# A change to a kernel

A Trainium2 kernel in raw Bass. Each change is traced through the code before it is run; then its result is given, and at the end why.

## The inputs

From the reference program:

~~~python
kernel_name = 'mk_gnn_ffn_d1_gnn_r16_01e7d6'
~~~

The reference program's inputs, by name, type and shape:

~~~text
x: float32 [625, 512]
src: int32 [10625]
dst: int32 [10625]
L0_gnn_eps: float32 []
L0_gnn_W1: float32 [512, 1024]
L0_gnn_b1: float32 [1024]
L0_gnn_g1: float32 [1024]
L0_gnn_be1: float32 [1024]
L0_gnn_W2: float32 [1024, 512]
L0_gnn_b2: float32 [512]
L0_gnn_g2: float32 [512]
L0_gnn_be2: float32 [512]
L0_ffn_Wr: float32 [512, 64]
L0_ffn_sWg: float32 [2, 512, 512]
L0_ffn_sWu: float32 [2, 512, 512]
L0_ffn_sWd: float32 [2, 512, 512]
L0_ffn_Wg: float32 [64, 512, 512]
L0_ffn_Wu: float32 [64, 512, 512]
L0_ffn_Wd: float32 [64, 512, 512]
~~~

## The kernel

This version passes the check below. Parts that the changes do not touch are left out, as marked.

~~~python
import concourse.bass as bass
from concourse import mybir
from contextlib import ExitStack
f32 = mybir.dt.float32
f32r = mybir.dt.float32r
bf16 = mybir.dt.bfloat16
i16 = mybir.dt.int16
i32 = mybir.dt.int32
u32 = mybir.dt.uint32
ALU = mybir.AluOpType
ACT = mybir.ActivationFunctionType
AX = mybir.AxisListType
def gnn_moe_kernel(nc, x_in, src_in, dst_in, eps_in, W1, b1, g1, be1, W2, b2, g2, be2,
                   Wr, sWg, sWu, sWd, Wg, Wu, Wd, out):
    N, D = x_in.shape
    NE = src_in.shape[0]
    H = W1.shape[1]
    E = Wg.shape[0]
    NS = sWg.shape[0]
    TOPK = 6
    EPS = 1e-5
    P = 125
    T = N // P
    C = NE // P
    assert N == T * P and NE == C * P and D == 512 and H == 2 * D and E == 64
    KD = D // 128
    KH = H // 128
    U = 11
    CP = -(-C // U) * U
    HALF = 313
    NP = 2 * HALF
    PART = (HALF, N - HALF)
    BIG, SMALL = 64, 32
    CAP = BIG + SMALL
    AW = D // 2
    HW = AW + D // 4
# ... lines 37 to 42 left out
    AHEAD = 4
    FIXED = 6
    NBIG = 22
    CAPS = [CAP] * NBIG + [BIG] * (E - NBIG)
    PRE = 5 * 16
    NGU = 2 * KD
    NPIECE = NGU + T
    ctx = ExitStack()
    with ctx:
        base = [-(-nc.sbuf_base // 64) * 64]
        def region(size):
            at = base[0]
# ... lines 55 to 64 left out
            def place(self, name, shape, dt):
                n = mybir.dt.size(dt)
                for s in shape[1:]:
                    n *= s
                t = nc.alloc_sbuf_tensor_at(name, shape, dt, offset=self.at)
                self.at += -(-n // 32) * 32
                assert self.at <= self.end, (name, self.at - self.end)
                return t
# ... lines 73 to 76 left out
        rAT = Region(T * N * 4)
# ... lines 78 to 82 left out
        ident = m("ident", [128, 128], f32)
# ... lines 84 to 88 left out
        before = m("before", [P, P], bf16)
# ... lines 90 to 92 left out
        pidx = m("pidx", [128, 1], f32)
# ... lines 94 to 101 left out
        after = m("after", [C, 1], f32)
# ... lines 103 to 109 left out
        st6 = m("st6", [128, T, 6], f32)
        mv = m("mv", [128, T, 2], f32)
# ... lines 112 to 119 left out
        order = m("order", [1, E], i32)
# ... lines 121 to 125 left out
        padcol = m("padcol", [128, 1], f32)
        wr_f = m("wr_f", [128, KD, E], f32)
        iotaAB = m("iotaAB", [128, 2, 128], f32)
        x_sb = rX.place("x_sb", [P, T, D], f32)
        h0 = rH0.place("h0", [P, T, D], f32)
        rH0.rewind()
        xn = rH0.place("xn", [P, T, D], f32)
# ... lines 133 to 136 left out
        rAT.rewind()
        zb = rAT.place("zb", [128, 2, NP], f32)
        rAT.rewind()
        z2 = rAT.place("z2", [128, KD, NP], f32)
        lg = rAT.place("lg", [P, T, E + 2], f32)
        top8 = rAT.place("top8", [P, T, 8], f32)
# ... lines 143 to 148 stand in the diff
        rAT.rewind()
        sums = [rAT.place("sum0", [P, T, D], f32)]
        src_i = rHT.place("src_i", [C, P], i32)
        dstf = rHT.place("dstf", [C, P], f32)
        srcf = rHT.place("srcf", [C, P], f32)
        zrows = rHT.place("zrows", [P, D], f32)
        dst_i = rHT.place("dst_i", [C, P], i32)
        rHT.rewind()
        hT = rHT.place("hT", [128, KD, NP], f32)
        rHT.rewind()
        xnT = rHT.place("xnT", [128, KD, N], f32)
# ... lines 160 to 172 left out
        perm = rWin.place("perm", [E, E], f32)
# ... lines 174 to 177 left out
        orderB = rWin.place("orderB", [128, E], f32)
# ... lines 179 to 182 left out
        sw = [rOh.place(f"sw{i}", [128, KD, 512], f32) for i in range(3)]
        ring += w1 + w2 + [ring_x]
        onehot = [rOh.place("onehot0", [P, T, 2, 128], bf16), rRt.place("onehot1", [P, T, 2, 128], bf16)]
        gate = rRt.place("gate", [P, T, E], f32)
        slotv = rRt.place("slotv", [P, T, E], f32)
        maskb = rRt.place("maskb", [P, T, E], bf16)
        gid = rRt.place("gid", [P, T, E, 5], bf16)
        idx_sb = rRt.place("idx_sb", [CAP, E], i32)
        gates = rRt.place("gates", [128, E, 2], f32)
        pad = rRt.place("pad", [CAP, E], f32)
        cntb = rRt.place("cntb", [128, E], f32)
        idv = rRt.place("idv", [128, 2], f32)
# ... lines 195 to 200 left out
        ps = ctx.enter_context(nc.psum_tensor("ps", [128, 8, 512], f32))
        x_tab = nc.dram_tensor("x_tab", [TAB, D], f32, kind="Internal").ap()
        out_tab = [nc.dram_tensor(f"out_tab{i}", [TAB, D], f32, kind="Internal").ap() for i in range(2)]
        def sem(name):
            return ctx.enter_context(nc.semaphore(name))
        s_edges, s_x, s_vec, s_eps, s_wr = (sem(n) for n in
                                            ("edges_in", "x_in", "vectors_in", "eps_in", "router_in"))
        s_w1 = [sem(f"w1_in{i}") for i in range(2)]
        s_w2 = [sem(f"w2_in{i}") for i in range(2)]
        s_sw = [sem(f"shared_in{i}") for i in range(3)]
        s_ring = [sem(f"ring_in{i}") for i in range(NR)]
        s_pre = sem("prefilled")
        s_cst = sem("constants")
        s_v = sem("vector_step")
        s_a = sem("scalar_step")
        s_edgef, s_edgeT, s_bnd, s_bndT, s_bmx, s_bmxT, s_brow = (sem(n) for n in (
            "edges_float", "edges_T", "bounds", "bounds_T", "bounds_max", "bounds_row_T", "block_rows"))
        s_vecT, s_oh, s_win, s_adj, s_atc, s_at, s_h0 = (sem(n) for n in (
            "vectors_T", "onehot_src", "windows", "adjacency", "aT_copied", "aT_ready", "h0_ready"))
        s_ac, s_aT = sem("A_copied"), sem("A_transposed")
        s_agg, s_hT, s_hpad = (sem(n) for n in ("aggregated", "hT_ready", "hT_padded"))
        s_var, s_root = sem("variance"), sem("root")
        s_z, s_zc, s_sc, s_r = (sem(n) for n in ("z_product", "z_copied", "bn_scale", "relu_done"))
        s_h2T, s_x1 = sem("h2_T"), sem("x1_piece")
        s_xn, s_xnp, s_xnT = sem("xn_tile"), sem("xn_T"), sem("xnT_ready")
        s_xtab, s_lg, s_lgc = sem("x_tab_out"), sem("logits"), sem("logits_copied")
# ... lines 227 to 232 stand in the diff
        s_lv = sem("extra_step")
        s_acc = sem("base_sum")
        s_sg, s_su, s_sd = sem("shared_gate"), sem("shared_up"), sem("shared_down")
        s_ssilu, s_smul, s_sy = sem("shared_silu"), sem("shared_h"), sem("shared_added")
        s_g, s_u, s_th, s_d, s_tx = (sem(n) for n in ("gate_product", "up_product", "h_T", "down_product", "x_T"))
        s_silu, s_mul, s_hc, s_y = (sem(n) for n in ("silu_done", "h_done", "hT_copied", "y_ready"))
        s_xg = [sem(f"x_gathered{i}") for i in range(NX)]
        s_xc = sem("xT_copied")
        s_go = sem("indirect_let_through")
        s_scat = [sem(f"y_added{i}") for i in range(2)]
        s_sum0 = sem("sums0_in")
        s_sum1 = [sem(f"sums1_in{t}") for t in range(T)]
        s_fin0, s_fin, s_out = sem("out_tile_half"), sem("out_tile"), sem("out_done")
# ... lines 246 to 263 left out
        WIDE = [HW if c > BIG else AW for c in CAPS]
        GAP = 2
        units = [(e, n) for e in range(NS) for n in range(NPIECE)]
# ... lines 267 to 270 left out
        def _(sp):
            sp.dma_start(dst_i[:], dst_in.rearrange("(c p) -> c p", p=P)).then_inc(s_edges, 16)
            sp.dma_start(src_i[:], src_in.rearrange("(c p) -> c p", p=P)).then_inc(s_edges, 16)
            sp.dma_start(x_sb[:], x_in.rearrange("(t p) d -> p t d", p=P)).then_inc(s_x, 16)
# ... lines 275 to 279 left out
            for r in range(3):
                sp.dma_start(sw[r][:], shared[r][0]).then_inc(s_sw[r], 16)
            done = (s_g, s_u, s_d)
            number = {j: j for j in range(FIXED)}
            for i, (r, j) in enumerate(items):
                if i == 8:
                    sp.wait_ge(s_z, KH)
                if i == 10:
                    sp.wait_ge(s_z, KH + KD)
# ... lines 289 to 292 left out
                if i >= NR:
                    r0, j0 = items[i - NR]
                    sp.wait_ge(done[r0], j0 + 1)
# ... lines 296 to 308 left out
            sp.wait_ge(s_sy, NS * T)
            sp.wait_ge(s_scat[0], total * 16 + 8 * E)
            sp.dma_start(sums[0][:], out_tab[0][0:N, :].rearrange("(t p) d -> p t d", p=P)).then_inc(s_sum0, 16)
# ... lines 312 to 314 left out
            for t in range(T):
                sp.wait_ge(s_fin, t + 1)
                sp.dma_start(out[t * P:(t + 1) * P, :], x_sb[:, t, :]).then_inc(s_out, 16)
            sp.wait_ge(s_out, 16 * T)
        @block.gpsimd
        def _(pool):
            g = nc.gpsimd
            g.iota(iota16[:], pattern=[[1, N]], base=0, channel_multiplier=0).then_inc(s_cst, 1)
            g.memset(ident[:], 0.0).then_inc(s_cst, 1)
# ... lines 324 to 327 left out
            g.iota(pidx[:], pattern=[[0, 1]], base=0, channel_multiplier=1, **imp).then_inc(s_cst, 1)
# ... lines 329 to 333 left out
            g.dma_start(x_tab[DUMMY:TAB, :], zrows[0:CAP, :]).then_inc(s_pre, 16)
            for tab in out_tab:
                g.dma_start(tab[0:N, :].rearrange("(t p) d -> p t d", p=P),
                            zrows[:].unsqueeze(1).broadcast_to([P, T, D])).then_inc(s_pre, 16)
                g.dma_start(tab[DUMMY:TAB, :], zrows[0:CAP, :]).then_inc(s_pre, 16)
# ... lines 339 to 348 left out
            g.iota(padcol[:], pattern=[[0, 1]], base=DUMMY, channel_multiplier=1, **imp).then_inc(s_cst, 1)
            g.iota(gid[:, :, :, 0], pattern=[[128, T], [0, E]], base=0, channel_multiplier=0, **imp).then_inc(s_cst, 1)
            g.iota(gid[:, :, :, 1], pattern=[[P - 128, T], [0, E]], base=0, channel_multiplier=1, **imp).then_inc(s_cst, 1)
            pool.wait_ge(s_xn, T)
            g.dma_start(x_tab[0:N, :].rearrange("(t p) d -> p t d", p=P), xn[:]).then_inc(s_xtab, 16)
            pool.wait_ge(s_pre, PRE)
            pool.wait_ge(s_xtab, 16)
            def gather(j):
                pool.wait_ge(s_idx, j + 1)
# ... lines 358 to 395 left out
        def _(act):
            sc = nc.scalar
            at = 0
# ... lines 399 to 403 left out
            def a_copy(b):
# ... lines 405 to 410 left out
                sc.activation(ablk[:, 0:4 * P], ps[0:P, q, 0:4 * P], ACT.Copy).then_inc(s_ac, 1)
                sc.activation(ablk[:, 4 * P:N], ps[0:P, q + 1, 0:P], ACT.Copy).then_inc(s_ac, 1)
            def at_copy(b):
# ... lines 414 to 416 left out
                sc.activation(aT[b % 2][:, 0:4, :], ps[0:P, 4, 0:4 * P].rearrange("p (s n) -> p s n", s=4),
                              ACT.Copy).then_inc(s_atc, 1)
                sc.activation(aT[b % 2][:, 4, :], ps[0:P, 7, 0:P], ACT.Copy).then_inc(s_atc, 1)
            def agg_copy(b):
                act.wait_ge(s_agg, b + 1)
                sc.activation(hT[:, :, b * P:(b + 1) * P],
                              ps[:, 5, 0:KD * P].rearrange("p (k n) -> p k n", k=KD), ACT.Copy).then_inc(s_hT, 1)
            a_copy(0)
            for b in range(1, T):
                a_copy(b)
                at_copy(b - 1)
                if b == 1:
                    act.wait_ge(s_var, 1)
                    sc.activation(vroot[0:P, :], veps[0:P, :], ACT.Sqrt).then_inc(s_root, 1)
# ... lines 431 to 435 left out
            def z_copy(i, dst, bias):
                act.wait_ge(s_z, i + 1)
                q = 2 * (i % 2)
                sc.activation(dst.rearrange("p (h n) -> p h n", h=2), ps[:, q:q + 2, 0:HALF], ACT.Identity,
                              bias=vcols[:, bias:bias + 1]).then_inc(s_zc, 1)
# ... lines 441 to 444 left out
            for f in range(KH):
                act.wait_ge(s_var, 2 + f)
                sc.activation(vroot[:, 0:1], veps[:, 0:1], ACT.Sqrt).then_inc(s_root, 1)
# ... lines 448 to 454 left out
            act.wait_ge(s_sc, KH)
            z_copy(KH, z2[:, 0, :], 3 * KH)
            for d in range(KD):
                i = KH + d
                act.wait_ge(s_var, 2 + i)
                sc.activation(vroot[:, 0:1], veps[:, 0:1], ACT.Sqrt).then_inc(s_root, 1)
# ... lines 461 to 465 left out
            act.wait_ge(s_var, 2 + KH + KD)
            sc.activation(vroot[0:P, :], veps[0:P, :], ACT.Sqrt).then_inc(s_root, 1)
            def xn_copy(t):
                act.wait_ge(s_xnp, t + 1)
                sc.activation(xnT[:, :, t * P:(t + 1) * P],
                              ps[:, t % 2, 0:KD * P].rearrange("p (k n) -> p k n", k=KD), ACT.Copy).then_inc(s_xnT, 1)
            def lg_copy(t):
                act.wait_ge(s_lg, t + 1)
                sc.activation(lg[:, t, 0:E], ps[0:P, 2 + t, 0:E], ACT.Copy).then_inc(s_lgc, 1)
# ... lines 475 to 480 left out
            sc.activation(gate[:], gate[:], ACT.Exp).then_inc(s_exp, 1)
            def shared_silu(i):
                e, f, h = i // NGU, i % NGU // 2, i % 2
                act.wait_ge(s_sg, i + 1)
# ... lines 485 to 488 left out
                if i == NGU:
                    act.wait_ge(s_sd, T)
                sc.activation(hsT[:, f, h * HALF:h * HALF + PART[h]], ps[:, 5, 0:PART[h]],
                              ACT.Silu).then_inc(s_ssilu, 1)
            def unit(e, n):
                if n < NGU:
                    shared_silu(e * NGU + n)
                if e + 1 < NS:
                    if n == NGU - 1:
                        act.dma_start(sw[0][:], shared[0][e + 1]).then_inc(s_sw[0], 16)
                    if n == NGU:
                        act.wait_ge(s_su, NGU * (e + 1))
                        act.dma_start(sw[1][:], shared[1][e + 1]).then_inc(s_sw[1], 16)
                    if n == NPIECE - 1:
                        act.wait_ge(s_sd, T * (e + 1))
                        act.dma_start(sw[2][:], shared[2][e + 1]).then_inc(s_sw[2], 16)
            def x_copy(j, h, rows):
# ... lines 506 to 508 left out
                sc.activation(xT[h][:, :, 0:rows], ps[:, 4, 0:KD * rows].rearrange("p (k n) -> p k n", k=KD),
                              ACT.Copy).then_inc(s_xc, 1)
            def silu(j, h, wide):
# ... lines 512 to 514 left out
                sc.activation(hs[h][:, 0:wide], ps[:, 0, 0:wide], ACT.Silu).then_inc(s_silu, 1)
            def h_copy(j, wide):
                act.wait_ge(s_th, j + 1)
                sc.activation(hTj[:, 0:wide], ps[:, 2, 0:wide], ACT.Copy).then_inc(s_hc, 1)
            def y_copy(j, h, added, rows):
# ... lines 520 to 522 left out
                sc.activation(ysb[h][0:BIG, 0:AW], ps[0:BIG, 3, 0:AW], ACT.Copy)
                last = sc.activation(ysb[h][0:BIG, AW:D], ps[BIG:128, 3, 0:AW], ACT.Copy)
                if rows > BIG:
                    for q in range(4):
                        last = sc.activation(ysb[h][BIG:CAP, q * 128:(q + 1) * 128],
                                             ps[q * SMALL:(q + 1) * SMALL, 3, AW:HW], ACT.Copy)
# ... lines 529 to 542 stand in the diff
                    x_copy(j + 1, (j + 1) % 2, CAPS[j + 1])
                if j in unit_at:
                    unit(*unit_at[j])
                if j >= 1:
                    y_copy(j - 1, (j - 1) % 2, (j - 1) // 2, CAPS[j - 1])
            h_copy(E - 1, WIDE[E - 1])
# ... lines 549 to 558 left out
        def _(dve):
            v = nc.vector
            n_v = [0]
            def link(ins):
                n_v[0] += 1
                ins.then_inc(s_v, 1)
                dve.wait_ge(s_v, n_v[0])
# ... lines 566 to 580 left out
            v.tensor_scalar(bounds[:, 0:T], touch[:], fromend[:], None, ALU.mult).then_inc(s_bnd, 1)
            v.tensor_scalar(bounds[:, T:2 * T], touch[:], after[:], None, ALU.mult).then_inc(s_bnd, 1)
# ... lines 583 to 591 left out
            v.tensor_reduce(bmax[:], ps[0:2 * T, 7, 0:C], axis=AX.X, op=ALU.max).then_inc(s_bmx, 1)
# ... lines 593 to 624 left out
            def windows(b):
                lo = dve.value_load(brow_i[0:1, b:b + 1], min_val=0, max_val=C - 1)
# ... lines 627 to 629 left out
                with dve.Fori(0, n) as i:
                    c = nc.s_assert_within(lo + i * U, 0, CP - U,
                                           skip_runtime_bounds_check_because="lo + U n <= CP")
                    v.tensor_tensor(win[:, bass.ds(i * U, U), :],
                                    iota16[0:P, b * P:(b + 1) * P].unsqueeze(1).broadcast_to([P, U, P]),
                                    dcol[:, bass.ds(c, U)].unsqueeze(2).broadcast_to([P, U, P]),
                                    ALU.is_equal).then_inc(s_win, 1)
            def newton(n, m_):
                link(v.reciprocal(rstd[0:m_, 0:n], vroot[0:m_, 0:n]))
                link(v.tensor_tensor(vtmp[0:m_, 0:n], rstd[0:m_, 0:n], rstd[0:m_, 0:n], ALU.mult))
# ... lines 640 to 651 stand in the diff
                newton(T, P)
                for t in range(T):
                    v.tensor_scalar(dst[:, t, :], src[:, t, :], mv[0:P, t, 0:1], rstd[0:P, t:t + 1],
                                    ALU.subtract, ALU.mult).then_inc(done, 1)
            windows(0)
            more_sources(0)
# ... lines 658 to 666 left out
            def at_diag(b):
                dve.wait_ge(s_atc, 2 * b + 2)
                sl = aT[b % 2][:, b, :]
                v.scalar_tensor_tensor(sl, ident[0:P, 0:P], eps1[:], sl, ALU.mult, ALU.add).then_inc(s_at, 1)
            dve.wait_ge(s_pre, PRE)
            v.memset(hT[:, :, N:NP], 0.0).then_inc(s_hpad, 1)
# ... lines 673 to 677 left out
            v.tensor_tensor(x_sb[:], x_sb[:], h0[:], ALU.add).then_inc(s_v, 1)
# ... lines 679 to 681 left out
            def bn_stats_of(z, i):
                dve.wait_ge(s_zc, i + 1)
# ... lines 684 to 686 left out
                v.tensor_scalar(veps[:, 0:1], mv[:, 0, 1:2], EPS, None, ALU.add).then_inc(s_var, 1)
# ... lines 688 to 696 left out
                if f + 1 < KH:
                    bn_stats_of(zb[:, (f + 1) % 2, :], f + 1)
            def x1_piece(d):
                q = 4 + 2 * (d % 2)
                dve.wait_ge(s_h2T, d + 1)
                v.tensor_tensor(x_sb[:, 0:4, d * 128:(d + 1) * 128], x_sb[:, 0:4, d * 128:(d + 1) * 128],
# ... lines 703 to 708 stand in the diff
                if d + 1 < KD:
                    bn_stats_of(z2[:, d + 1, :], KH + d + 1)
                if d >= 1:
# ... lines 712 to 718 stand in the diff
            v.memset(lg[:, :, E:E + 2], NEG)
            for t in range(T):
                dve.wait_ge(s_lgc, t + 1)
                ins = v.max(top8[:, t, :], lg[:, t, 0:E])
            link(ins)
            v.tensor_tensor(gate[:], lg[:, :, 0:E], top8[:, :, 0:1].broadcast_to([P, T, E]),
                            ALU.subtract).then_inc(s_shift, 1)
            link(v.memset(top8[:, :, TOPK:8], NEG))
            for t in range(T):
# ... lines 728 to 739 stand in the diff
                link(v.tensor_copy(gid[:, :, a:, 2], of))
# ... lines 741 to 753 stand in the diff
                if e == FIXED:
                    dve.wait_ge(s_sorted, 1)
                n = 256 if CAPS[e] > BIG else 128
                v.tensor_tensor(onehot[e % 2][:].rearrange("p t a c -> p t (a c)")[:, :, 0:n],
                                iotaAB[0:P, :, :].rearrange("p a c -> p (a c)")[:, 0:n].unsqueeze(1).broadcast_to([P, T, n]),
                                slotv[:, :, e:e + 1].broadcast_to([P, T, n]), ALU.is_equal).then_inc(s_oneh, 1)
            def sort_keys():
                link(v.tensor_scalar(key[:], cntb[0:E, :], float(E), None, ALU.mult))
                link(v.memset(key[:, 0:FIXED], 1.0e6))
                link(v.scalar_tensor_tensor(key[:], iotaAB[0:E, 0, 0:E], -1.0, key[:], ALU.mult, ALU.add))
                link(v.tensor_tensor(keyd[:], key[:], ident[0:E, 0:E], ALU.mult))
                link(v.tensor_reduce(kcol[:, 0:1], keyd[:], axis=AX.X, op=ALU.add))
                link(v.tensor_scalar(keyd[:], key[:], kcol[:, 0:1], None, ALU.is_gt))
                link(v.tensor_reduce(kcol[:, 1:2], keyd[:], axis=AX.X, op=ALU.add))
                link(v.tensor_scalar(kcol[:, 1:2], kcol[:, 1:2], -FAR, None, ALU.add))
                v.tensor_scalar(perm[:], iotaAB[0:E, 0, 0:E], kcol[:, 1:2], None, ALU.is_equal).then_inc(s_perm, 1)
                link(v.tensor_tensor(keyd[:], cntb[0:E, :], ident[0:E, 0:E], ALU.mult))
                link(v.tensor_reduce(kcol[:, 2:3], keyd[:], axis=AX.X, op=ALU.add))
                v.tensor_scalar(cntL[:], ones_f[:], kcol[:, 2:3], None, ALU.mult).then_inc(s_perm, 1)
# ... lines 773 to 781 stand in the diff
                              ps[0:P, 3, 0:T * E].rearrange("p (t e) -> p t e", t=T)[:, :, FIXED:])
                three_parts(ps[0:P, 2, 0:T * E].rearrange("p (t e) -> p t e", t=T)[:, :, FIXED:],
                            FIXED).then_inc(s_sorted, 1)
            rows = ps[:, 7, 0:16].rearrange("p (a c) -> p a c", a=2)
            def indices(e):
                dve.wait_ge(s_prep, e + 1)
# ... lines 788 to 799 stand in the diff
                    link(v.tensor_scalar(extra[:, a:b], cntb[:, a:b], float(CAPS[a]), None, ALU.is_gt))
                    for k in range(CAPS[a] + BIG, N, BIG):
                        link(v.scalar_tensor_tensor(extra[:, a:b], cntb[:, a:b], float(k), extra[:, a:b], ALU.is_gt, ALU.add))
                link(v.memset(cmp64, 1.0))
                link(v.tensor_tensor_scan(incl, cmp64, extra, 0.0, ALU.mult, ALU.add))
                link(v.tensor_scalar(cmp64, incl, pidx[:], None, ALU.is_le))
# ... lines 806 to 817 left out
                for r in range(3):
                    v.tensor_scalar(diag[:, r, :], ident[0:MAXOV, 0:MAXOV], ocol[:, r:r + 1], None,
                                    ALU.mult).then_inc(s_ovc, 1)
# ... lines 821 to 826 left out
            def mult(j, h, ga, gb, wide):
                dve.wait_ge(s_silu, j + 1)
                dve.wait_ge(s_u, j + 1)
                last = v.scalar_tensor_tensor(hs[h][:, 0:AW], hs[h][:, 0:AW], ga, ps[:, 1, 0:AW], ALU.mult, ALU.mult)
                if wide > AW:
                    last = v.scalar_tensor_tensor(hs[h][:, AW:wide], hs[h][:, AW:wide], gb, ps[:, 1, AW:wide],
                                                  ALU.mult, ALU.mult)
                last.then_inc(s_mul, 1)
            def unit(e, n):
                if n < NGU:
                    i = e * NGU + n
                    f, h = n // 2, n % 2
                    dve.wait_ge(s_ssilu, i + 1)
                    dve.wait_ge(s_su, i + 1)
                    part = hsT[:, f, h * HALF:h * HALF + PART[h]]
                    v.tensor_tensor(part, part, ps[:, 6, 0:PART[h]], ALU.mult).then_inc(s_smul, 1)
                else:
                    t = n - NGU
                    i = e * T + t
                    dve.wait_ge(s_sd, i + 1)
                    if i == 0:
                        dve.wait_ge(s_acc, 1)
                    if i >= T:
# ... lines 850 to 866 stand in the diff
                    slot_onehot(j + AHEAD + 2)
                mult(j, j % 2, gates[:, j, 0:1], gates[:, j, 1:2], WIDE[j])
                if j in unit_at:
                    unit(*unit_at[j])
                if j == 3:
                    extra_tiles()
# ... lines 873 to 875 left out
            with dve.If(total > 0):
                with dve.Fori(0, total) as o:
                    e = dve.value_load(ovrow[0:1, bass.ds(o, 1)], min_val=0, max_val=E - 1)
                    dve.wait_ge(s_scat[0], o * 16 + 8 * E)
                    dve.wait_ge(s_prep, o + E)
# ... lines 881 to 887 left out
                    v.tensor_tensor(onehot[0][:, :, 0, :], iotaAB[0:P, 0:1, :].broadcast_to([P, T, 128]),
                                    lsv[:].unsqueeze(2).broadcast_to([P, T, 128]), ALU.is_equal).then_inc(s_oneh, 1)
                    v.tensor_scalar(lcol[:, 1:2], lcol[:, 0:1], pidx[:], padcol[:], ALU.is_le, ALU.mult).then_inc(s_lv, 1)
                    dve.wait_ge(s_prep, o + (E + 1))
                    v.tensor_reduce(lgate[:], rows[:, 0, 2:5], axis=AX.X, op=ALU.add)
                    v.tensor_reduce(lcol[:, 2:3], rows[:, 0, 0:2], axis=AX.X, op=ALU.add).then_inc(s_lv, 1)
                    dve.wait_ge(s_lv, o * 3 + 3)
                    v.tensor_tensor(lidx[:], lcol[0:BIG, 2:3], lcol[0:BIG, 1:2], ALU.add).then_inc(s_idx, 1)
                    dve.wait_ge(s_idx, o + (E + 1))
                    mult(o + E, 0, lgate[:], None, AW)
            dve.wait_ge(s_sum0, 16)
            dve.wait_ge(s_sy, NS * T)
            for t in range(T):
                v.tensor_tensor(x_sb[:, t, :], x_sb[:, t, :], sums[0][:, t, :], ALU.add).then_inc(s_fin0, 1)
            for t in range(T):
                dve.wait_ge(s_sum1[t], 16)
                dve.wait_ge(s_fin0, t + 1)
                v.tensor_tensor(x_sb[:, t, :], x_sb[:, t, :], sums[1][:, t, :], ALU.add).then_inc(s_fin, 1)
        @block.tensor
        def _(pe):
            t_ = nc.tensor
# ... lines 909 to 911 left out
            t_.transpose(ps[0:P, 6, C:2 * C], srcf[:], ident[0:C, 0:C]).then_inc(s_edgeT, 1)
            pe.wait_ge(s_bnd, 2)
            t_.transpose(ps[0:2 * T, 7, 0:C], bounds[:], ident[0:C, 0:C]).then_inc(s_bndT, 1)
            pe.wait_ge(s_bmx, 1)
            t_.transpose(ps[0:1, 7, 128:128 + 2 * T], bmax[:], ident[0:2 * T, 0:2 * T]).then_inc(s_bmxT, 1)
# ... lines 917 to 920 left out
            t_.transpose(ps[:, 6, 256:256 + NV], vrows[:], ident[0:NV, 0:NV]).then_inc(s_vecT, 1)
            t_.matmul(ps[0:P, 6, 300:301], ones_row[:], eps_sb[:], start=True, stop=True).then_inc(s_vecT, 1)
            pe.wait_ge(s_brow, 1)
            before_b = [0]
            def adjacency(b):
                q = 2 * (b % 2)
                outs = ((ps[0:P, q, 0:4 * P], 0, 4 * P), (ps[0:P, q + 1, 0:P], 4 * P, N))
                lo = pe.value_load(brow_i[0:1, b:b + 1], min_val=0, max_val=C - 1)
# ... lines 929 to 978 left out
            for f in range(KH):
# ... lines 980 to 982 left out
                if f >= 2:
                    pe.wait_ge(s_zc, f - 1)
# ... lines 985 to 1004 left out
            def h2_transpose(d):
                q = 4 + 2 * (d % 2)
                pe.wait_ge(s_r, KH + d + 1)
                if d >= 2:
                    pe.wait_ge(s_x1, d - 1)
# ... lines 1010 to 1013 left out
            pe.wait_ge(s_zc, KH - 1)
            z2_product(0, range(0, KH - 2))
            pe.wait_ge(s_zc, KH)
            z2_product(1, range(0, KH - 2))
            z2_product(0, range(KH - 2, KH))
            z2_product(1, range(KH - 2, KH))
            for d in range(2, KD):
# ... lines 1021 to 1028 stand in the diff
                if t >= 2:
                    pe.wait_ge(s_xnT, t - 1)
                for k in range(KD):
                    last = t_.transpose(ps[:, t % 2, k * P:(k + 1) * P], xn[:, t, :].rearrange("p (c k) -> p k c", k=KD)[:, k, :],
                                        ident[0:P, 0:P])
                last.then_inc(s_xnp, 1)
# ... lines 1035 to 1042 left out
            pe.wait_ge(s_x1, KD)
# ... lines 1044 to 1047 left out
            def positions():
                pe.wait_ge(s_cst, 17)
                pe.wait_ge(s_mask, 1)
                for t in range(T):
                    for s in range(t + 1):
                        t_.matmul(ps[0:P, 7, t * E:(t + 1) * E], before[:] if s == t else ones_b[:, 0:P],
                                  maskb[:, s, :], start=(s == 0), stop=(s == t))
                for s in range(T):
                    last = t_.matmul(ps[:, 7, T * E:(T + 1) * E], ones_b[:], maskb[:, s, :], start=(s == 0),
                                     stop=(s == T - 1))
# ... lines 1058 to 1067 stand in the diff
                    for t in range(T):
# ... lines 1069 to 1074 stand in the diff
                for r in range(3):
# ... lines 1076 to 1117 stand in the diff
                    pe.wait_ge(s_xc, j)
                for k in range(KD):
                    last = t_.transpose(ps[:, 4, k * rows:(k + 1) * rows], xg[h][0:rows, :].rearrange("p (c k) -> p k c", k=KD)[:, k, :],
                                        ident[0:rows, 0:rows])
                last.then_inc(s_tx, 1)
            def tiled(bank, big, small, w, done):
# ... lines 1124 to 1132 left out
                last.then_inc(done, 1)
# ... lines 1134 to 1142 left out
            def down(j, w, wide):
                pe.wait_ge(s_hc, j + 1)
                if not isinstance(j, int) or j >= 1:
                    pe.wait_ge(s_y, j)
                def big(k):
                    at = (k % 2) * 128 + (k // 2) * BIG
                    return hTj[:, at:at + BIG]
                def small(k):
# ... lines 1151 to 1166 stand in the diff
                                         start=True, stop=True)
                last.then_inc(s_moved, 1)
# ... lines 1169 to 1183 stand in the diff
                pe.wait_ge(s_xc, j + 1)
                if j >= 1:
# ... lines 1186 to 1197 stand in the diff
                if j == 4:
                    extra_spread()
# ... lines 1200 to 1205 stand in the diff
                    down(j - 1, weights(2, j - 1), WIDE[j - 1])
            h_transpose(E - 1, 1, WIDE[E - 1])
            down(E - 1, weights(2, E - 1), WIDE[E - 1])
            total = pe.value_load(ovrow[0:1, 2 * MAXOV:2 * MAXOV + 1], min_val=0, max_val=MAXOV)
            with pe.If(total > 0):
                with pe.Fori(0, total) as o:
                    pe.wait_ge(s_oneh, o + (E + 1))
# ... lines 1213 to 1215 left out
                    last.then_inc(s_prep, 1)
# ... lines 1217 to 1248 left out
~~~

## The check

Each version is built for the chip and then run in the instruction-level simulator with its race detector on. The run must end, and the outputs must be finite and agree with the reference within bounds. A version can fail by a data race, a semaphore race, a deadlock, NaN or inf, wrong values, a read of memory that it has not written, or a refusal by the build. The simulator fills memory that was never written with NaN and refuses most reads of bytes that still belong to an earlier tile.

## Change 1, to the kernel above

~~~diff
--- before.py
+++ after.py
@@ -143,6 +143,7 @@
         rsum = rAT.place("rsum", [P, 2, T], f32)
         ocol = rAT.place("ocol", [MAXOV, 8], f32)
         kcol = rAT.place("kcol", [E, 4], f32)
+        st4 = rAT.place("st4", [P, T, KD, 6], f32)
         rAT.rewind()
         hsT = rAT.place("hsT", [128, KD, NP], f32)
         slotT, gateT = hsT[0:E, KD - 2, 0:N], hsT[0:E, KD - 1, 0:N]
@@ -227,6 +228,7 @@
         s_shift, s_exp, s_mask, s_pos, s_route = (sem(n) for n in (
             "logits_less_max", "exps", "mask", "positions", "routed"))
         s_oneh, s_prep, s_idx = sem("slot_onehot"), sem("slot_product"), sem("index_ready")
+        s_ids, s_gts = sem("first_row_products"), sem("first_gates_ready")
         s_srtT, s_srtC, s_perm, s_moved, s_sorted = (sem(n) for n in (
             "slots_gates_T", "slots_gates_T_copied", "order_matrix", "columns_moved", "sorted"))
         s_ovc, s_ovB, s_ov = sem("extra_cols"), sem("extra_spread"), sem("extra_ready")
@@ -529,14 +531,15 @@
                 last.then_inc(s_y, 1)
             for n in range(GAP):
                 unit(*units[n])
-            act.wait_ge(s_srtT, 1)
-            sc.activation(slotT[:, 0:4 * P], ps[0:E, 0, 0:4 * P], ACT.Copy)
-            sc.activation(slotT[:, 4 * P:N], ps[0:E, 1, 0:P], ACT.Copy)
-            sc.activation(gateT[:, 0:4 * P], ps[0:E, 2, 0:4 * P], ACT.Copy)
-            sc.activation(gateT[:, 4 * P:N], ps[0:E, 1, 128:128 + P], ACT.Copy).then_inc(s_srtC, 1)
             x_copy(0, 0, CAPS[0])
             for j in range(E):
                 silu(j, j % 2, WIDE[j])
+                if j == 0:
+                    act.wait_ge(s_srtT, 1)
+                    sc.activation(slotT[:, 0:4 * P], ps[0:E, 5, 0:4 * P], ACT.Copy)
+                    sc.activation(slotT[:, 4 * P:N], ps[0:E, 2, 0:P], ACT.Copy)
+                    sc.activation(gateT[:, 0:4 * P], ps[0:E, 6, 0:4 * P], ACT.Copy)
+                    sc.activation(gateT[:, 4 * P:N], ps[0:E, 2, 128:128 + P], ACT.Copy).then_inc(s_srtC, 1)
                 if j >= 1:
                     h_copy(j - 1, WIDE[j - 1])
                 if j + 1 < E:
@@ -640,12 +643,14 @@
                 link(v.tensor_tensor(vtmp[0:m_, 0:n], vtmp[0:m_, 0:n], veps[0:m_, 0:n], ALU.mult))
                 link(v.tensor_scalar(vtmp[0:m_, 0:n], vtmp[0:m_, 0:n], -0.5, 1.5, ALU.mult, ALU.add))
                 link(v.tensor_tensor(rstd[0:m_, 0:n], rstd[0:m_, 0:n], vtmp[0:m_, 0:n], ALU.mult))
-            def layernorm(dst, src, roots, done):
-                for t in range(T):
-                    v.bn_stats(st6[0:P, t, :], src[:, t, :])
+            def layernorm(dst, src, roots, done, pieces=None):
+                if pieces is None:
+                    for t in range(T):
+                        v.bn_stats(st6[0:P, t, :], src[:, t, :])
                 link(v.memset(marks[:, T:T + 1], 0.0))
                 for t in range(T):
-                    v.bn_aggr(mv[0:P, t, :], st6[0:P, t, :])
+                    v.bn_aggr(mv[0:P, t, :], st6[0:P, t, :] if pieces is None else
+                              pieces[:, t, :, :].rearrange("p d s -> p (d s)"))
                 link(v.memset(marks[:, T:T + 1], 0.0))
                 v.tensor_scalar(veps[0:P, :], mv[0:P, :, 1], EPS, None, ALU.add).then_inc(s_var, 1)
                 dve.wait_ge(s_root, roots)
@@ -703,6 +708,9 @@
                                 ps[0:P, q, :].rearrange("p (t n) -> p t n", t=4), ALU.add)
                 v.tensor_tensor(x_sb[:, 4, d * 128:(d + 1) * 128], x_sb[:, 4, d * 128:(d + 1) * 128],
                                 ps[0:P, q + 1, 0:128], ALU.add).then_inc(s_x1, 1)
+                dve.wait_ge(s_x1, d + 1)
+                for t in range(T):
+                    v.bn_stats(st4[:, t, d, :], x_sb[:, t, d * 128:(d + 1) * 128])
             bn_stats_of(z2[:, 0, :], KH)
             for d in range(KD):
                 bn_scale(KH + d, 3 * KH + KD + d, 3 * KH + 2 * KD + d)
@@ -712,7 +720,7 @@
                     x1_piece(d - 1)
             x1_piece(KD - 1)
             dve.wait_ge(s_x1, KD)
-            layernorm(xn, x_sb, 2 + KH + KD, s_xn)
+            layernorm(xn, x_sb, 2 + KH + KD, s_xn, st4)
             dve.wait_ge(s_xn, T)
             v.tensor_tensor(x_sb[:], x_sb[:], xn[:], ALU.add).then_inc(s_acc, 1)
             NEG = -3.0e38
@@ -728,12 +736,7 @@
                 ins = v.match_replace(lmark[:, t, :], top8[:, t, :], lg[:, t, :], -NEG)
             link(ins)
             v.tensor_scalar(maskb[:], lmark[:, :, 0:E], 1.0e38, None, ALU.is_gt).then_inc(s_mask, 1)
-            dve.wait_ge(s_exp, 1)
             dve.wait_ge(s_mask, 1)
-            link(v.tensor_tensor(gate[:], gate[:], maskb[:], ALU.mult))
-            link(v.tensor_reduce(rsum[:, 0, :], gate[:], axis=AX.X, op=ALU.add))
-            link(v.reciprocal(rsum[:, 1, :], rsum[:, 0, :]))
-            link(v.tensor_tensor(gate[:], gate[:], rsum[:, 1, :].unsqueeze(2).broadcast_to([P, T, E]), ALU.mult))
             dve.wait_ge(s_cst, 17)
             left = lg[:, :, 0:E]
             def three_parts(of, a):
@@ -741,13 +744,17 @@
                 link(v.tensor_tensor(left[:, :, a:], of, gid[:, :, a:, 2], ALU.subtract))
                 link(v.tensor_copy(gid[:, :, a:, 3], left[:, :, a:]))
                 return v.tensor_tensor(gid[:, :, a:, 4], left[:, :, a:], gid[:, :, a:, 3], ALU.subtract)
-            three_parts(gate[:], 0)
+            def gates_of_all():
+                dve.wait_ge(s_exp, 1)
+                link(v.tensor_tensor(gate[:], gate[:], maskb[:], ALU.mult))
+                link(v.tensor_reduce(rsum[:, 0, :], gate[:], axis=AX.X, op=ALU.add))
+                link(v.reciprocal(rsum[:, 1, :], rsum[:, 0, :]))
+                link(v.tensor_tensor(gate[:], gate[:], rsum[:, 1, :].unsqueeze(2).broadcast_to([P, T, E]), ALU.mult))
+                three_parts(gate[:], 0).then_inc(s_route, 1)
             dve.wait_ge(s_pos, 1)
-            v.tensor_copy(cntb[:], ps[:, 7, T * E:(T + 1) * E])
             link(v.scalar_tensor_tensor(slotv[:], maskb[:], -FAR, ps[0:P, 7, 0:T * E].rearrange("p (t e) -> p t e", t=T),
                                         ALU.mult, ALU.add))
-            v.tensor_scalar(pad[:], cntb[0:CAP, :], pidx[0:CAP, :], padcol[0:CAP, :], ALU.is_le,
-                            ALU.mult).then_inc(s_route, 1)
+            v.tensor_copy(cntb[:], ps[:, 7, T * E:(T + 1) * E])
             def slot_onehot(e):
                 if e >= 2:
                     dve.wait_ge(s_prep, e - 1)
@@ -773,9 +780,9 @@
                 v.tensor_scalar(numL[:], ones_f[:], pidx[0:E, :], None, ALU.mult).then_inc(s_perm, 1)
             def take_sorted():
                 dve.wait_ge(s_moved, 1)
-                link(v.tensor_copy(cntb[:], ps[:, 1, 256:256 + E]))
-                v.tensor_copy(orderB[:], ps[:, 1, 256 + E:256 + 2 * E])
-                v.tensor_copy(order[:], ps[0:1, 1, 256 + E:256 + 2 * E])
+                link(v.tensor_copy(cntb[:], ps[:, 3, T * E:(T + 1) * E]))
+                v.tensor_copy(orderB[:], ps[:, 3, (T + 1) * E:(T + 2) * E])
+                v.tensor_copy(order[:], ps[0:1, 3, (T + 1) * E:(T + 2) * E])
                 v.tensor_scalar(pad[:, FIXED:], cntb[0:CAP, FIXED:], pidx[0:CAP, :], padcol[0:CAP, :], ALU.is_le,
                                 ALU.mult)
                 v.tensor_copy(slotv[:, :, FIXED:],
@@ -788,12 +795,19 @@
                 a = 2 if CAPS[e] > BIG else 1
                 v.tensor_reduce(gates[:, e, 0:a], rows[:, 0:a, 2:5], axis=AX.X, op=ALU.add)
                 link(v.tensor_reduce(idv[:, 0:a], rows[:, 0:a, 0:2], axis=AX.X, op=ALU.add))
-                if e == 0:
-                    dve.wait_ge(s_route, 1)
                 last = v.tensor_tensor(idx_sb[0:BIG, e:e + 1], idv[0:BIG, 0:1], pad[0:BIG, e:e + 1], ALU.add)
                 if a == 2:
                     last = v.tensor_tensor(idx_sb[BIG:CAP, e:e + 1], idv[BIG:CAP, 1:2], pad[BIG:CAP, e:e + 1], ALU.add)
                 last.then_inc(s_idx, 1)
+            def first_indices(e):
+                dve.wait_ge(s_ids, e + 1)
+                link(v.tensor_reduce(idv[:], rows[:, :, 0:2], axis=AX.X, op=ALU.add))
+                v.tensor_tensor(idx_sb[0:BIG, e:e + 1], idv[0:BIG, 0:1], pad[0:BIG, e:e + 1], ALU.add)
+                v.tensor_tensor(idx_sb[BIG:CAP, e:e + 1], idv[BIG:CAP, 1:2], pad[BIG:CAP, e:e + 1],
+                                ALU.add).then_inc(s_idx, 1)
+            def first_gates(e):
+                dve.wait_ge(s_prep, e + 1)
+                v.tensor_reduce(gates[:, e, :], rows[:, :, 2:5], axis=AX.X, op=ALU.add).then_inc(s_gts, 1)
             def extra_tiles():
                 dve.wait_ge(s_sorted, 1)
                 for a, b in ((0, NBIG), (NBIG, E)):
@@ -850,17 +864,28 @@
                         dve.wait_ge(s_sy, i - T + 1)
                     v.tensor_tensor(x_sb[:, t, :], x_sb[:, t, :], ps[0:P, 5, :], ALU.add).then_inc(s_sy, 1)
             slot_onehot(0)
+            dve.wait_ge(s_oneh, 1)
+            link(v.tensor_scalar(pad[:], cntb[0:CAP, :], pidx[0:CAP, :], padcol[0:CAP, :], ALU.is_le, ALU.mult))
+            slot_onehot(1)
+            first_indices(0)
+            first_indices(1)
             unit(*units[0])
-            slot_onehot(1)
-            for e in range(AHEAD):
-                indices(e)
-                slot_onehot(e + 2)
-                if 1 <= e + 1 < GAP:
-                    unit(*units[e + 1])
-                if e == 0:
-                    sort_keys()
+            gates_of_all()
+            unit(*units[1])
+            first_gates(0)
+            first_gates(1)
+            slot_onehot(2)
+            sort_keys()
+            indices(2)
+            slot_onehot(3)
+            indices(3)
+            slot_onehot(4)
+            mult(0, 0, gates[:, 0, 0:1], gates[:, 0, 1:2], WIDE[0])
             take_sorted()
-            for j in range(E):
+            indices(AHEAD)
+            slot_onehot(AHEAD + 1)
+            slot_onehot(AHEAD + 2)
+            for j in range(1, E):
                 if j + AHEAD < E:
                     indices(j + AHEAD)
                 if j + AHEAD + 2 < E:
@@ -1021,8 +1046,15 @@
                 pe.wait_ge(s_zc, KH + d - 1)
                 z2_product(d, range(KH))
                 h2_transpose(d - 2)
+            def keep_warm(n):
+                for _ in range(n):
+                    t_.matmul(ps[:, 0, :], ident[:], hT[:, 0, 0:512], start=True, stop=True)
+            pe.wait_ge(s_zc, KH + KD - 1)
+            keep_warm(2)
             h2_transpose(KD - 2)
+            keep_warm(3)
             h2_transpose(KD - 1)
+            keep_warm(5)
             pe.wait_ge(s_zc, KH + KD)
             def xn_transpose(t):
                 pe.wait_ge(s_xn, t + 1)
@@ -1058,10 +1090,9 @@
                 last.then_inc(s_pos, 1)
             def slot_product(e):
                 pe.wait_ge(s_oneh, e + 1)
-                if e == 0:
-                    pe.wait_ge(s_route, 1)
-                else:
-                    pe.wait_ge(s_idx, e)
+                pe.wait_ge(s_idx, e)
+                if e == 2:
+                    pe.wait_ge(s_gts, 2)
                 if e == FIXED:
                     pe.wait_ge(s_sorted, 1)
                 for a in range(2 if CAPS[e] > BIG else 1):
@@ -1069,6 +1100,24 @@
                         last = t_.matmul(ps[:, 7, 8 * a:8 * a + 5], onehot[e % 2][:, t, a, :], gid[:, t, e, :],
                                          start=(t == 0), stop=(t == T - 1))
                 last.then_inc(s_prep, 1)
+            def first_product(e, lo, hi, done):
+                for a in range(2):
+                    for t in range(T):
+                        last = t_.matmul(ps[:, 7, 8 * a + lo:8 * a + hi], onehot[e][:, t, a, :], gid[:, t, e, lo:hi],
+                                         start=(t == 0), stop=(t == T - 1))
+                last.then_inc(done, 1)
+            def first_rows(e):
+                pe.wait_ge(s_oneh, e + 1)
+                if e >= 1:
+                    pe.wait_ge(s_idx, e)
+                first_product(e, 0, 2, s_ids)
+            def first_gates(e):
+                if e == 0:
+                    pe.wait_ge(s_route, 1)
+                    pe.wait_ge(s_idx, 2)
+                else:
+                    pe.wait_ge(s_gts, e)
+                first_product(e, 2, 5, s_prep)
             def extra_spread():
                 pe.wait_ge(s_ovc, 3)
                 pe.wait_ge(s_idx, 4 + AHEAD + 1)
@@ -1076,42 +1125,48 @@
                     last = t_.matmul(ps[:, 7, 128 + r * MAXOV:128 + (r + 1) * MAXOV], ones_f[:], diag[:, r, :],
                                      start=True, stop=True)
                 last.then_inc(s_ovB, 1)
-            def unit(e, n):
+            def unit(e, n, parts=(0, 1)):
                 if n < NGU:
                     i = e * NGU + n
                     f, h = n // 2, n % 2
-                    c0 = h * HALF
-                    if n == 0:
-                        pe.wait_ge(s_sw[0], 16 * (e + 1))
-                    if i == 0:
-                        pe.wait_ge(s_lgc, T)
-                    elif n == 0:
-                        pe.wait_ge(s_sy, T * e)
-                    else:
-                        pe.wait_ge(s_ssilu, i)
-                    for k in range(KD):
-                        last = t_.matmul(ps[:, 5, 0:PART[h]], sw[0][:, k, f * 128:(f + 1) * 128],
-                                         xnT[:, k, c0:c0 + PART[h]], start=(k == 0), stop=(k == KD - 1))
-                    last.then_inc(s_sg, 1)
-                    if n == 0:
-                        pe.wait_ge(s_sw[1], 16 * (e + 1))
-                    if i >= 1:
-                        pe.wait_ge(s_smul, i)
-                    for k in range(KD):
-                        last = t_.matmul(ps[:, 6, 0:PART[h]], sw[1][:, k, f * 128:(f + 1) * 128],
-                                         xnT[:, k, c0:c0 + PART[h]], start=(k == 0), stop=(k == KD - 1))
-                    last.then_inc(s_su, 1)
+                    if 0 in parts:
+                        shared_gate(e, n, i, f, h, h * HALF)
+                    if 1 in parts:
+                        shared_up(e, n, i, f, h, h * HALF)
                 else:
-                    t = n - NGU
-                    if t == 0:
-                        pe.wait_ge(s_sw[2], 16 * (e + 1))
-                        pe.wait_ge(s_smul, NGU * (e + 1))
-                    else:
-                        pe.wait_ge(s_sy, e * T + t)
-                    for k in range(KD):
-                        last = t_.matmul(ps[0:P, 5, :], hsT[:, k, t * P:(t + 1) * P], sw[2][:, k, :],
-                                         start=(k == 0), stop=(k == KD - 1))
-                    last.then_inc(s_sd, 1)
+                    shared_down(e, n - NGU)
+            def shared_gate(e, n, i, f, h, c0):
+                if n == 0:
+                    pe.wait_ge(s_sw[0], 16 * (e + 1))
+                if i == 0:
+                    pe.wait_ge(s_lgc, T)
+                elif n == 0:
+                    pe.wait_ge(s_sy, T * e)
+                else:
+                    pe.wait_ge(s_ssilu, i)
+                for k in range(KD):
+                    last = t_.matmul(ps[:, 5, 0:PART[h]], sw[0][:, k, f * 128:(f + 1) * 128],
+                                     xnT[:, k, c0:c0 + PART[h]], start=(k == 0), stop=(k == KD - 1))
+                last.then_inc(s_sg, 1)
+            def shared_up(e, n, i, f, h, c0):
+                if n == 0:
+                    pe.wait_ge(s_sw[1], 16 * (e + 1))
+                if i >= 1:
+                    pe.wait_ge(s_smul, i)
+                for k in range(KD):
+                    last = t_.matmul(ps[:, 6, 0:PART[h]], sw[1][:, k, f * 128:(f + 1) * 128],
+                                     xnT[:, k, c0:c0 + PART[h]], start=(k == 0), stop=(k == KD - 1))
+                last.then_inc(s_su, 1)
+            def shared_down(e, t):
+                if t == 0:
+                    pe.wait_ge(s_sw[2], 16 * (e + 1))
+                    pe.wait_ge(s_smul, NGU * (e + 1))
+                else:
+                    pe.wait_ge(s_sy, e * T + t)
+                for k in range(KD):
+                    last = t_.matmul(ps[0:P, 5, :], hsT[:, k, t * P:(t + 1) * P], sw[2][:, k, :],
+                                     start=(k == 0), stop=(k == KD - 1))
+                last.then_inc(s_sd, 1)
             def x_transpose(j, h, landed_at, rows):
                 pe.wait_ge(s_xg[h], landed_at)
                 if not isinstance(j, int) or j >= 1:
@@ -1151,16 +1206,18 @@
                     return hTj[:, AW + k * SMALL:AW + (k + 1) * SMALL]
                 tiled(3, big, small if wide > AW else None, w, s_d)
             def sort_transposes():
-                for bank, src, at in ((0, slotv, 0), (2, gate, 128)):
+                pe.wait_ge(s_ssilu, GAP)
+                pe.wait_ge(s_smul, GAP)
+                for bank, src, at in ((5, slotv, 0), (6, gate, 128)):
                     for t in range(T):
-                        o = ps[0:E, bank, t * P:(t + 1) * P] if t < 4 else ps[0:E, 1, at:at + P]
+                        o = ps[0:E, bank, t * P:(t + 1) * P] if t < 4 else ps[0:E, 2, at:at + P]
                         last = t_.transpose(o, src[:, t, :], ident[0:P, 0:P])
                 last.then_inc(s_srtT, 1)
             def sort_products():
                 pe.wait_ge(s_srtC, 1)
                 pe.wait_ge(s_perm, 3)
                 for i, lhs in enumerate((cntL, numL)):
-                    t_.matmul(ps[:, 1, 256 + i * E:256 + (i + 1) * E], lhs[:], perm[:], start=True, stop=True)
+                    t_.matmul(ps[:, 3, (T + i) * E:(T + i + 1) * E], lhs[:], perm[:], start=True, stop=True)
                 for bank, src in ((3, slotT), (2, gateT)):
                     for t in range(T):
                         last = t_.matmul(ps[0:P, bank, t * E:(t + 1) * E], src[:, t * P:(t + 1) * P], perm[:],
@@ -1169,15 +1226,12 @@
             def weights(r, j):
                 pe.wait_ge(s_ring[slot_of(r, j)], landed(r, j))
                 return ring[slot_of(r, j)]
-            unit(*units[0])
+            unit(*units[0], parts=(0,))
             positions()
+            unit(*units[0], parts=(1,))
+            first_rows(0)
+            first_rows(1)
             unit(*units[1])
-            for e in range(AHEAD):
-                slot_product(e)
-                if e == 0:
-                    sort_transposes()
-                if e == 1:
-                    sort_products()
             x_transpose(0, 0, 16, CAPS[0])
             for j in range(E):
                 h = j % 2
@@ -1186,12 +1240,20 @@
                     pe.wait_ge(s_silu, j)
                 gate_up(0, xT[h], weights(0, j), s_g, CAPS[j])
                 if j == 0:
+                    first_gates(0)
+                    first_gates(1)
+                    slot_product(2)
+                    sort_transposes()
+                if j == 1:
                     pe.wait_ge(s_sorted, 1)
                 if j >= 1:
                     h_transpose(j - 1, 1 - h, WIDE[j - 1])
                 if j + 1 < E:
                     x_transpose(j + 1, (j + 1) % NX, 16 * ((j + 1) // NX + 1), CAPS[j + 1])
-                if j + AHEAD < E:
+                if j == 0:
+                    slot_product(3)
+                    sort_products()
+                elif j + AHEAD < E:
                     if j == 6:
                         pe.wait_ge(s_ov, 1)
                     slot_product(j + AHEAD)
@@ -1200,6 +1262,8 @@
                 if j >= 1:
                     pe.wait_ge(s_mul, j)
                 gate_up(1, xT[h], weights(1, j), s_u, CAPS[j])
+                if j == 0:
+                    slot_product(AHEAD)
                 if j in unit_at:
                     unit(*unit_at[j])
                 if j >= 1:
~~~

### Trace

1. Hunks in order.
 - `st4` is placed in `rAT`. Semaphores `s_ids` and `s_gts` are new.
 - ACT: the four slot/gate copies move behind `silu(0)` and read banks 5, 2, 6, 2.
 - DVE: `layernorm` takes `pieces`, and `x1_piece` runs `bn_stats` into `st4`. The gate chain becomes `gates_of_all`; `pad` and `cntb` move.
 - `take_sorted` reads counts and order from bank 3. `first_indices` and `first_gates` are new. The DVE start is reordered and its loop begins at 1.
 - PE: `keep_warm` writes bank 0. `slot_product` waits change, and `first_rows` and `first_gates` use bank 7. `unit` is split.
 - PE: the sort transposes use banks 5, 6, 2 and the sort products banks 3, 2, both inside j=0. The `s_sorted` wait moves to j=1.

2. Space in `rAT`. The region is 5*625*4 = 12500 bytes. z2 takes 4*626*4 = 10016, lg 1320 padded to 1344 (11360), top8 160 (11520), rsum 64, ocol 32, kcol 32 (11648), and st4 480 (12128). It fits. hsT ends at 10016 and sums0 at 10240, so neither reaches st4.

3. Are the piecewise statistics sound? `x1_piece(d)` increments `s_x1` to d+1, and `dve.wait_ge(s_x1, d + 1)` precedes the `bn_stats` reads, covering the DVE read-after-write. Each t gets four 6-value groups of 128 elements, equal counts, and `bn_aggr` takes 24 contiguous values. The linked memset of `marks` stands between the last `bn_stats` and `bn_aggr`. All 512 columns are covered and partitions are 0:P on both sides.

4. `keep_warm`: who else touches bank 0? `z_copy(i)` reads banks 2*(i%2) and the next. The wait `s_zc >= 11` covers i=0..10; i=10 used banks 0 and 1, while i=11 uses 2 and 3. `h2_transpose` uses 4 to 7. The later `xn_transpose(0)` is on the same PE queue, where matmuls complete in order. The output is 512 fp32, one bank. hT columns 0:512 were written by `agg_copy` for all 128 partitions. xnT overlays hT, but `xn_copy` waits for `s_xnp`, raised after the warm matmuls. The relu destination lies in left-out lines; no printed line puts it in `rHT`.

5. Can the `s_zc >= 11` wait block? It needs z product 10 and its copy. Both precede h2_transpose(2), and x1_piece(0) needs only h2T 1, already issued. No printed cycle exists.

6. Bank 7 after `positions`. DVE reads it for slotv (linked) and then for cntb with no increment. PE's `first_rows(0)` writes it after `s_oneh >= 1`, raised by the onehot that follows the cntb copy in the strict FIFO of DVE. The `pad` instruction reads cntb after `dve.wait_ge(s_oneh, 1)`, so that same-engine dependency has its wait too.

7. First products. first_rows(0) raises s_ids to 1. `first_indices(0)` reduces rows 0:2, links, and raises s_idx to 1. first_rows(1) waits for oneh 2 and idx 1 before overwriting. first_gates(0) waits for route 1 and idx 2, and raises s_prep to 1. DVE raises s_gts to 1, and first_gates(1) waits for it before s_prep 2. slot_product(2) waits for oneh 3, idx 2, gts 2. Every read of bank 7 ends before the next write. Each accumulation group closes before the next `start`, so clearing the has_written bits of the bank harms nothing, as the Trainium skill's PSUM page describes.

8. Does `gates_of_all` race with first_rows on gid? DVE writes columns 2, 3, 4; PE reads 0:2. The bytes are disjoint, and columns 0 and 1 are behind `s_cst` 17. The readers of 2:5 wait for `s_route`, now raised by the last part. `gate` is written after `s_exp` and `s_mask`.

9. Onehot buffers. slot_onehot(2) waits for prep 1, (3) for prep 2, (4) for 3, (5) for 4, (6) for 5 and `s_sorted`. first_gates(0) and (1) are the last readers of onehots 0 and 1, and they raise prep 1 and 2. That matches.

10. Start of the three engines.
 - PE: gate 0, positions, up 0, rows 0 and 1, unit 1, x_transpose(0), gate_up(0), gates 0 and 1, product 2, sort_transposes, x_transpose(1), product 3, sort_products, gate_up(1), product 4.
 - DVE: indices 0 and 1, unit 0, gates, unit 1, first_gates, onehot 2, keys, indices 2, onehot 3, indices 3 (prep 4), onehot 4, mult(0), take_sorted, indices 4 (prep 5).
 - Product 3 needs oneh 4 and idx 3, both before indices 3. mult(0) needs s_u 1, before product 4. Product 4 needs oneh 5 and idx 4, before mult(0). take_sorted needs s_moved, already issued.
 - ACT: units 0 and 1, x_copy(0), silu(0), sort copies, x_copy(1). PE reaches sort_products with srtT raised. No cycle.

11. Sort banks. Banks 5 and 6 are free after `s_ssilu` 2 and `s_smul` 2. Bank 2 was last read by `lg_copy(0)`, covered by `s_lgc` T. While ACT copies, PE writes banks 4 and 7; sort_products waits for `s_srtC` before touching 2 and 3. Bank 3 holds 0:320 for slots, 320:384 counts, 384:448 order, within 512. Overwriting starts with h_transpose(0) in bank 2 and down(0) in bank 3, both at j=1 after `pe.wait_ge(s_sorted, 1)`, which follows all take_sorted reads. Banks 0 and 1 no longer hold sort data, so gate_up at j=0 needs no such wait.

12. slotT and gateT sit in hsT chunks 2 and 3. Units 0 and 1 write chunk 0. A later unit writing chunk 2 waits for `s_sg`, raised by PE after sort_products in its order.

13. Does the DVE loop from 1 lose work of j=0? Indices 4, onehot 6 and mult(0) are done by hand, and onehot 5 also. `if j in unit_at` for j=0 is dropped, while ACT and PE keep it. The definition of `unit_at` is left out; with key 0 present DVE would be one unit short in order and could stall. No printed line shows key 0.

14. Gates for e=0 are read by mult(0) long after first_gates, with linked instructions of `sort_keys` between. take_sorted rewrites only columns FIXED and up, while products 3 and 4 use lower ones. s_prep and s_idx totals stay one per expert, so `o + E` waits in the tail still fit.

15. Weighing. No printed race, cycle or wrong value was found. The riskiest new access is sort_products in banks 2 and 3 shared with h_transpose and down, closed by `pe.wait_ge(s_sorted, 1)` at j=1. Open residues are `unit_at` and the relu destination. The forecast is a pass.

Verdict before the run: it passes the check (chance of passing: 79 in 100).

### Result

The version passed the check. It also gave the right result on a Trainium2 chip.

## Why change 1 passed

A near version failed with a data race:

~~~text
RaceCondition: Single-core race (core 0)
READ(cntb_164) without proper synchronization with prior op WRITE(cntb_164) which is DVE instruction #372, but this READ is only synchronized with DVE instructions through #371.
Prior Instruction I-4900 : DVE TensorCopy wait:S[vector_step]>=151 out=[dt.float32@cntb_164_set:[[64, 128], [1, 64]]] in=[dt.float32@ps_set+3904:[[4096, 128], [1, 64]]] 
[cut]
~~~

From that version to this one:

~~~diff
--- before.py
+++ after.py
@@ -865,4 +865,5 @@
                     v.tensor_tensor(x_sb[:, t, :], x_sb[:, t, :], ps[0:P, 5, :], ALU.add).then_inc(s_sy, 1)
             slot_onehot(0)
+            dve.wait_ge(s_oneh, 1)
             link(v.tensor_scalar(pad[:], cntb[0:CAP, :], pidx[0:CAP, :], padcol[0:CAP, :], ALU.is_le, ALU.mult))
             slot_onehot(1)
~~~

The place most easily broken is the new `pad` instruction. It reads `cntb`, and the change moved `v.tensor_copy(cntb[:], ...)` behind the linked `slotv` instruction. That copy has no increment of its own. `slot_onehot(0)` is issued after it and raises `s_oneh`. `dve.wait_ge(s_oneh, 1)` then makes DVE wait for that later instruction before `pad` reads the counts.

The near version lacks only this wait. Its message names the write as DVE #372, the TensorCopy with `vector_step>=151`, reading `ps_set+3904`. That is bank 7, column 320 (3904 - 3584), so it is the `cntb` copy. The read was synchronized only through #371, likely the linked `slotv` instruction. The message does not print the reader, but the differing lines point to `pad`.

The deciding rule is that issue order on DVE does not protect a read of what an earlier DVE compute instruction wrote. The message applies it, and the Trainium skill's VectorE page says the DRAIN does not make such a read safe.

In the kernel before the change the copy stood before the linked `slotv` instruction, whose wait covered it before `pad` read. The passing version's result on the chip was right; the near version on the chip is not run.

The trace in hindsight. The forecast was right. Step 6 decided it: it names the missing increment on the copy, the later onehot and the wait before `pad`. Step 15 ranks the sort banks as riskiest, while the near run shows the wait of step 6 as the one that mattered. Step 14 has one false clause: "take_sorted rewrites only columns FIXED and up". It also rewrites all of `cntb[:]`, `orderB[:]` and `order[:]`; its writes to `pad`, `slotv`, `gid` and `left` (a view of `lg`) are the ones limited to FIXED and up. Products 3 and 4 read none of the three, so nothing follows from it. Steps 4 and 13 rested on left-out lines: the relu destination and `unit_at`. The pass shows no race or stall from either in this run; that key 0 is absent from `unit_at` is likely.

To carry over. When a DVE write without an increment is moved behind the linked instruction that used to cover it, find for each later DVE read an explicit drain or a wait that covers the write, such as one on an increment raised by the write itself or by a later DVE compute instruction (not a nop).
